# A change to a kernel

A Trainium2 kernel in raw Bass. Each change is traced through the code before it is run; then its result is given, and at the end why.

## The inputs

From the reference program:

~~~python
kernel_name = 'mk_flamingo_gated_d2_seqx_r4_cf8d42'
~~~

The reference program's inputs, by name, type and shape:

~~~text
x: float32 [16, 112, 256]
ctx_1024: float32 [16, 375, 256]
mask_BxS2_bk0: bool [16, 375]
g_xattn: float32 [2]
g_ffn: float32 [2]
L0_xattn_kv_gate: float32 []
L0_xattn_gamma_media: float32 [256]
L0_xattn_beta_media: float32 [256]
L0_xattn_gamma_lat: float32 [256]
L0_xattn_beta_lat: float32 [256]
L0_xattn_Wq: float32 [256, 512]
L0_xattn_Wk: float32 [256, 512]
L0_xattn_Wv: float32 [256, 512]
L0_xattn_Wout: float32 [512, 256]
L0_ffn_gate_w: float32 [8, 256]
L0_ffn_w1: float32 [8, 512, 256]
L0_ffn_w2: float32 [8, 256, 512]
L0_ffn_w3: float32 [8, 512, 256]
L1_xattn_g1: float32 [256]
L1_xattn_b1: float32 [256]
L1_xattn_g2: float32 [256]
L1_xattn_b2: float32 [256]
L1_xattn_Wq: float32 [256, 1024]
L1_xattn_Wkv: float32 [256, 2048]
L1_xattn_Wout: float32 [1024, 256]
L1_ffn_w1: float32 [1024, 256]
L1_ffn_conv_w: float32 [1024, 1, 3]
L1_ffn_conv_b: float32 [1024]
L1_ffn_w2: float32 [256, 1024]
~~~

## The kernel

This version passes the check below. Parts that the changes do not touch are left out, as marked.

~~~python
from contextlib import ExitStack
import concourse.bass as bass
from concourse import mybir
F32 = mybir.dt.float32
F16 = mybir.dt.float16
BF16 = mybir.dt.bfloat16
U8 = mybir.dt.uint8
ALU = mybir.AluOpType
ACT = mybir.ActivationFunctionType
AX = mybir.AxisListType
NSEQ, TOK, DIM = 16, 112, 256
CTX = 375
CT, CP = 3, 125
KEYS = TOK + CTX
KW = 488
KB = 2
HEADS, HD = 8, 64
PAIRS = 4
EXPERTS, EB = 8, 4
FB = 8
CHUNK = 512
WSCALE = 64.0
# ... lines 23 to 30 left out
MOE_CHUNKS = 6
L1_Q = MOE0 + EXPERTS * MOE_CHUNKS
L1_K, L1_V, L1_O = L1_Q + 4, L1_Q + 8, L1_Q + 12
CHUNKS = L1_Q + 16
SHIFT = 2
FFN_WORDS = (KB * FB * 128 + FB * DIM) // 2
# ... lines 37 to 46 stand in the diff
HALVES = {"M": 2 * EXPERTS}
class Iteration:
    def __init__(self, n, like):
# ... lines 50 to 55 stand in the diff
        self.units = sum(UNITS[s] for s in "AB" if s in self.on)
    def at(self, per, local=0):
        if isinstance(self.n, int):
            past = {s: min(max(self.n - OFFSET[s], 0), NSEQ) for s in per}
# ... lines 60 to 65 stand in the diff
        return self.at(X1_PER, self.x1.index(task) + local)
    def seq(self, stage):
# ... lines 68 to 70 left out
    def pair_group(self, pair):
        if "A" in self.on:
            if pair < PAIRS:
# ... lines 74 to 136 stand in the diff
        def sb(name, shape, dt=F32):
            return stack.enter_context(nc.sbuf_tensor(name, shape, dt))
        def ps(name):
            return stack.enter_context(nc.psum_tensor(name, [128, 512], F32))
        def sem(name):
            return stack.enter_context(nc.semaphore(name))
        W = sb("weights", [128, CHUNKS * CHUNK + FFN_WORDS])
        WH = W[:].bitcast(F16)
        ffn0 = CHUNKS * 2 * CHUNK
# ... lines 146 to 152 stand in the diff
        router = sb("router", [128, KB, EXPERTS])
        idf = sb("identity_f32", [128, 128])
        idh = sb("identity_f16", [128, 128], F16)
# ... lines 156 to 164 left out
        kv = {0: sb("kv_A", [128, KB, 2, 512], F16), 1: sb("kv_B", [128, KB, 2, 512], F16)}
        latq = sb("latents_A", [128, KB, 2, TOK], F16)
        kT = sb("keys", [128, 2, 2, KW], F16)
# ... lines 168 to 174 stand in the diff
        rmin = sb("score_min", [128, 2])
# ... lines 176 to 182 stand in the diff
        xm = sb("x_M", [TOK, DIM])
        xb = sb("x_B", [TOK, DIM])
        xf = sb("x_F", [TOK, DIM])
        xn = sb("x_normed", [TOK, DIM])
        bn = sb("bn_stats", [128, 4, 6])
        mv = {s: sb(f"mean_var_{s}", [128, 4, 2]) for s in "PBMF"}
# ... lines 189 to 196 stand in the diff
        sh = sb("route_shifted", [TOK, 2, EXPERTS])
        gk = sb("route_keep", [TOK, 2, EXPERTS])
        s2 = sb("logits_without_first", [TOK, EXPERTS])
        rsc = sb("route_scalars", [TOK, 8])
        dw = sb("dense_weights", [TOK, EXPERTS])
        hpad = sb("ffn_hidden_padded", [128, 4, TOK + 2])
# ... lines 203 to 212 stand in the diff
        bS, bT, bO, bK, bV, bH, bX0, bX1 = (ps(n) for n in (
            "bank_scores", "bank_turn", "bank_out", "bank_keys", "bank_values", "bank_hidden",
            "bank_x0", "bank_x1"))
        bT16 = bT[:].bitcast(F16)[:, 0:2 * 4 * TOK].rearrange("p (a t c) -> p a t c", a=2, t=4)
        bX1h = bX1[:].bitcast(F16)
        consts_set = sem("consts_set")
        zeros_set = sem("zeros_set")
        vectors_loaded = sem("vectors_loaded")
        gates_ready = sem("gates_ready")
        gates_scaled = sem("gates_scaled")
        w_loaded = [sem(f"weights_loaded_{i}") for i in range(3)]
        w_hi, w_split = sem("weights_hi"), sem("weights_split")
        raw_loaded = [sem(f"ffn_raw_loaded_{i}") for i in range(3)]
        raw_used = sem("ffn_raw_used")
        wsum_ready, wsum_spread, ffn_w_ready = sem("wsum_ready"), sem("wsum_spread"), sem("ffn_w_ready")
        p_loaded, b_loaded = sem("p_loaded"), sem("b_loaded")
        stored = sem("stored")
        stats_ready = {s: sem(f"stats_ready_{s}") for s in "PBMF"}
        rstd_ready = {s: sem(f"rstd_ready_{s}") for s in "PBMF"}
# ... lines 232 to 238 stand in the diff
        scores_ready, scores_masked = sem("scores_ready"), sem("scores_masked")
        probs_ready, probs_split = sem("probs_ready"), sem("probs_split")
        probs_turned, turned_copied = sem("probs_turned"), sem("turned_copied")
        values_summed = sem("values_summed")
        out_normed, o_hi, x1_ready = sem("out_normed"), sem("o_hi"), sem("x1_ready")
        moe_hi, moe_ready = sem("moe_hi"), sem("moe_ready")
        route_shifted, route_exp = sem("route_shifted"), sem("route_exp")
        up_ready, tanh_ready = sem("up_ready"), sem("tanh_ready")
        gated, act_split = sem("gated"), sem("act_split")
        x0_filled, x0_drained = sem("x0_filled"), sem("x0_drained")
        x1_filled, x1_drained = sem("x1_filled"), sem("x1_drained")
        xq_ready = sem("xq_ready")
        conv_begun, conv_done, ffn_tanh, ffn_act = (
            sem("conv_begun"), sem("conv_done"), sem("ffn_tanh"), sem("ffn_act"))
        rate_ready, q2_ready, out_ready = sem("rate_ready"), sem("q2_ready"), sem("out_ready")
        def w(chunk, part, col, n):
            at = (2 * chunk + part) * CHUNK + col
            return WH[:, at:at + n]
        def layer_chunks(layer, group):
# ... lines 258 to 263 stand in the diff
                between(n)
                body(Iteration(n, n))
            with eng.Fori(LOOP[0], LOOP[1]) as n:
                body(Iteration(n, LOOP[0]))
            for n in range(LOOP[1], LAST):
                body(Iteration(n, n))
# ... lines 270 to 276 stand in the diff
                b = it.seq("P")
                sp.wait_ge(x1_ready, it.at({"A": 1}, 1 if "A" in it.on else 0))
                if "B" in it.on:
                    sp.wait_ge(x1_drained, it.x1_at(("b_turn", KB - 1)))
                elif it.like > 0:
                    before = Iteration(it.n - 1, it.like - 1)
                    sp.wait_ge(x1_drained, before.x1_at(("p_turn", KB - 1)))
                sp.dma_start(xa[:], x_in[b]).then_inc(p_loaded, 16)
                sp.dma_start(ctxb[0:CP], ctx_in[b].rearrange("(t p) d -> p t d", p=CP)).then_inc(p_loaded, 16)
                sp.dma_start(mask8[:], mask_in[b].to_broadcast([TOK, CTX])).then_inc(p_loaded, 16)
            def load_b(it):
                b = it.seq("B")
                before = Iteration(it.n - 1, it.like - 1 if isinstance(it.n, int) else it.like)
                last = ("p_turn", KB - 1) if "P" in before.on else ("b_turn", KB - 1)
                sp.wait_ge(x1_drained, before.x1_at(last))
# ... lines 292 to 317 left out
        def _(pool):
# ... lines 319 to 333 left out
            def rstd(stage, it, cols, twice):
# ... lines 335 to 339 left out
                if twice:
# ... lines 341 to 346 left out
                    pool.tensor_scalar(r[:, 4:5], r[:, 4:5], LN_EPS, None, ALU.add)
                    pool.drain()
                    pool.tensor_tensor(r[:, 4:5], r[:, 4:5], minus_half[:, 0:1], ALU.pow)
                    pool.drain()
# ... lines 351 to 358 stand in the diff
                        elif name in ("m_norm", "f_norm"):
                            rstd(name[0].upper(), it, 1, False)
# ... lines 361 to 367 stand in the diff
                            pool.wait_ge(zeros_set, 1)
# ... lines 369 to 383 stand in the diff
                    act_e.activation(w(c, 0, 0, CHUNK), W[:, (c + SHIFT) * CHUNK:(c + SHIFT + 1) * CHUNK],
                                     ACT.Copy, scale=WSCALE).then_inc(w_hi, 1)
            def split_experts():
                with act_e.Fori(0, EXPERTS) as e:
                    for i in range(MOE_CHUNKS):
                        c = e * MOE_CHUNKS + (MOE0 + i)
                        act_e.wait_ge(w_split, c - (SHIFT - 1))
                        act_e.activation(WH[:, bass.ds(c * (2 * CHUNK), CHUNK)],
                                         W[:, bass.ds((c + SHIFT) * CHUNK, CHUNK)],
                                         ACT.Copy, scale=WSCALE).then_inc(w_hi, 1)
# ... lines 394 to 403 left out
            def turned_copy(it, k):
                act_e.wait_ge(probs_turned, it.at(UNITS, k + 1))
                act_e.wait_ge(values_summed, it.at(UNITS, k))
                act_e.activation(PT[:, :, :, 0:TOK], bT16, ACT.Copy).then_inc(turned_copied, 1)
            def exp(it, k):
                layer, group, _ = it.group_of(k)
                g = layer + group
# ... lines 411 to 417 stand in the diff
                    p = task[1]
                    act_e.wait_ge(x0_filled, it.x0_at(task))
                    act_e.wait_ge(scores_ready, it.at(UNITS, 2 * p - 2))
                    for h in range(2):
                        r = slice(64 * h, 64 * h + 64)
                        last = act_e.activation(qT[r, p % 2, h, 0, 0:TOK], bX0[r, 0:TOK], ACT.Copy,
                                                scale=-0.125 / WSCALE)
                    last.then_inc(q_hi, 1)
                elif name == "k":
                    p = task[1]
                    act_e.wait_ge(k_ready, it.at(PAIR, p + 1))
                    act_e.wait_ge(scores_ready, it.at(UNITS, 2 * p - 2))
                    act_e.activation(kT[:, p % 2, 0, :], bK[:, 0:KW], ACT.Copy, scale=1 / WSCALE)\
                        .then_inc(k_hi, 1)
                elif name == "v":
                    p = task[1]
                    act_e.wait_ge(v_ready, it.at(PAIR, p + 1))
                    act_e.wait_ge(values_summed, it.at(UNITS, 2 * p - 2))
                    act_e.activation(vN[:, p % 2, 0], bV[:].rearrange("p (t d) -> p t d", t=4), ACT.Copy,
                                     scale=1 / WSCALE).then_inc(v_hi, 1)
# ... lines 438 to 474 stand in the diff
                                                scale=vec[:, V_CONVW + b:V_CONVW + b + 1],
                                                bias=vec[:, V_CONVB + b:V_CONVB + b + 1])
                    last.then_inc(conv_begun, 1)
                elif name == "f_act":
                    j = task[1]
                    act_e.wait_ge(conv_done, it.at({"F": 2}, j + 1))
                    act_e.activation(hpad[:, :, 1:TOK + 1], hact[:, 4 * j:4 * j + 4, :], ACT.Tanh, scale=0.5)\
# ... lines 482 to 488 stand in the diff
                        part(it, task)
# ... lines 490 to 493 left out
        def _(pe):
            pe.wait_ge(consts_set, 2)
            pe.wait_ge(zeros_set, 1)
            def proj_q(it, p):
                layer, group, j = it.pair_group(p)
                wq, _, _, _, step = layer_chunks(layer, group)
# ... lines 500 to 508 left out
            def proj_k(it, p):
                layer, group, j = it.pair_group(p)
                _, wk, _, _, step = layer_chunks(layer, group)
# ... lines 512 to 519 left out
            def proj_v(it, p):
                layer, group, j = it.pair_group(p)
                _, _, wv, _, step = layer_chunks(layer, group)
# ... lines 523 to 533 left out
            def scores(it, k):
                p, h = k // 2, k % 2
                pe.wait_ge(x0_drained, it.x0_at(("q", p)))
                pe.wait_ge(k_split, it.at(PAIR, p + 1))
                pe.wait_ge(scores_masked, it.at(UNITS, k))
                for n, (a, b) in enumerate(PASSES):
                    last = pe.matmul(bS[:, 0:KW], qT[:, p % 2, h, a, :], kT[:, p % 2, b, :],
                                     start=n == 0, stop=n == 2)
                last.then_inc(scores_ready, 1)
            def turn_probs(it, k):
                pe.wait_ge(probs_split, it.at(UNITS, k + 1))
# ... lines 545 to 551 stand in the diff
                p, h = k // 2, k % 2
                pe.wait_ge(turned_copied, it.at(UNITS, k + 1))
                pe.wait_ge(v_split, it.at(PAIR, p + 1))
                if k % HEADS == 0:
                    pe.wait_ge(out_normed, it.at(GROUP, k // HEADS))
# ... lines 557 to 570 left out
            def part(it, task):
                name = task[0]
                if name in ("q", "k", "v"):
                    p = task[1]
                    layer, _, j = it.pair_group(p)
# ... lines 576 to 582 left out
                if name in ("p_turn", "b_turn"):
                    stage, kb = name[0].upper(), task[1]
# ... lines 585 to 589 left out
                elif name in ("p_lat", "b_lat", "m_turn"):
# ... lines 591 to 596 left out
                    last.then_inc(x1_filled, 1)
                elif name == "o_turn":
# ... lines 599 to 602 left out
                    last.then_inc(x1_filled, 1)
                elif name == "o_proj":
                    layer, group, _ = group_of_task(it, task[1])
                    wo = layer_chunks(layer, group)[3]
# ... lines 607 to 613 stand in the diff
                elif name == "m_gate":
                    pe.wait_ge(x0_drained, it.x0_at(task, 0))
                    pe.wait_ge(x1_drained, it.x1_at(("m_turn",)))
                    for kb in range(KB):
                        last = pe.matmul(bX0[0:TOK, 0:EXPERTS], xmF[:, kb, :], router[:, kb, :],
                                         start=kb == 0, stop=kb == 1)
                    last.then_inc(x0_filled, 1)
                elif name == "m_up":
                    h = task[1]
                    e = h // 2
                    if h == 0:
                        pe.wait_ge(moe_ready, it.at({"M": 1}, 1))
                    pe.wait_ge(gated, it.at(HALVES, h))
                    first = MOE0 + MOE_CHUNKS * e
# ... lines 628 to 637 left out
                elif name == "m_down":
# ... lines 639 to 641 left out
                    first = MOE0 + MOE_CHUNKS * e + 4
# ... lines 643 to 649 stand in the diff
                elif name == "f_turn":
                    pe.wait_ge(xq_ready, it.at({"F": 1}, 1))
                    pe.matmul(bX1[:, 256:256 + TOK], fs[:, 2:3].to_broadcast([TOK, 128]), idf[0:TOK, 0:TOK],
                              start=True, stop=True)
                    for kb in range(KB):
                        last = pe.transpose(bX1h[:, TOK * kb:TOK * kb + TOK], xqh[:, 128 * kb:128 * kb + 128],
                                            idh[0:TOK, 0:TOK])
                    last.then_inc(x1_filled, 1)
# ... lines 658 to 675 left out
                elif name == "f_down":
# ... lines 677 to 680 left out
                    last.then_inc(x1_filled, 1)
            def between(n):
# ... lines 683 to 686 left out
                if n == 3:
# ... lines 688 to 690 left out
                    pe.wait_ge(w_split, CHUNKS)
# ... lines 692 to 717 stand in the diff
                dve.scalar_tensor_tensor(lo, raw, WSCALE, hi, ALU.mult, ALU.subtract).then_inc(w_split, 1)
# ... lines 719 to 766 left out
            def mask_scores(it, k):
# ... lines 768 to 771 left out
                dve.tensor_tensor_reduce(out=S[0:TOK, k % 2, 0:KEYS], in0=bS[0:TOK, 0:KEYS],
                                         in1=mask[layer][:, 0:KEYS], scale=1.0, scalar=3.0e38,
                                         op0=ALU.add, op1=ALU.min,
# ... lines 775 to 784 stand in the diff
                dve.wait_ge(values_summed, it.at(UNITS, k + 1))
                dve.reciprocal(rinv[0:TOK, :], rsum[0:TOK, layer + group, :])
                dve.drain()
                dve.tensor_tensor(wide[0:TOK, :].rearrange("p (h d) -> p h d", h=HEADS),
                                  bO[0:TOK, :].rearrange("p (h d) -> p h d", h=HEADS),
# ... lines 790 to 795 left out
            def norm_kv(it, stage, x):
# ... lines 797 to 814 left out
                dve.tensor_scalar(xn[:], x[:], mv[stage][0:TOK, CT, 0:1], r[0:TOK, CT:CT + 1],
                                  ALU.subtract, ALU.mult).then_inc(norm_ready[stage], 1)
            def norm_x(it, stage, x):
                stats(stage, x, 0).then_inc(stats_ready[stage], 1)
# ... lines 819 to 825 stand in the diff
                dve.drain()
                for i, (s, v) in enumerate(((lg, v1), (s2, v2))):
                    dve.tensor_reduce(v, s[:], AX.X, ALU.max)
                    dve.drain()
                    dve.scalar_tensor_tensor(rk[:, i, :], s[:], v, rev[:], ALU.is_equal, ALU.mult)
                    dve.drain()
                    dve.tensor_reduce(rsc[:, 2 + i:3 + i], rk[:, i, :], AX.X, ALU.max)
                    dve.drain()
                    dve.tensor_scalar(one[:, i, :], rk[:, i, :], rsc[:, 2 + i:3 + i], None, ALU.is_equal)
                    dve.tensor_scalar(gk[:, i, :], lg[:], -1.0, v, ALU.mult, ALU.max)
                    last = dve.tensor_scalar(sh[:, i, :], lg[:], v, 0.0, ALU.subtract, ALU.min)
                    if i == 0:
                        dve.drain()
                        dve.scalar_tensor_tensor(s2[:], one[:, 0, :], -3.0e38, lg[:], ALU.mult, ALU.add)
                        dve.drain()
                dve.drain()
                for i in range(2):
                    dve.tensor_tensor(gk[:, i, :], gk[:, i, :], lg[:], ALU.max)
# ... lines 844 to 849 stand in the diff
                dve.scalar_tensor_tensor(rk[:, 1, :], gk[:, 1, :], 0.0, sh[:, 1, :], ALU.is_ge, ALU.mult)
                dve.drain()
                dve.scalar_tensor_tensor(gk[:, 1, :], one[:, 0, :], 0.5, rk[:, 1, :], ALU.is_lt, ALU.mult,
                                         accum_out=rsc[:, 5:6])
                dve.drain()
                dve.reciprocal(rsc[:, 6:8], rsc[:, 4:6])
                dve.drain()
                dve.tensor_scalar(dw[:], one[:, 0, :], rsc[:, 6:7], None, ALU.mult)
                dve.drain()
                dve.scalar_tensor_tensor(dw[:], one[:, 1, :], rsc[:, 7:8], dw[:], ALU.mult, ALU.add)
                dve.drain()
                dve.tensor_scalar(dw[:], dw[:], tgs[0:TOK, 2:3], None, ALU.mult)
                dve.drain()
            def quantise(dst, src, scale_col, tmp):
                dve.tensor_scalar(tmp, src, scale_col, ROUND, ALU.mult, ALU.add)
                dve.drain()
                return dve.tensor_scalar(dst, tmp, ROUND, None, ALU.subtract)
            def part(it, task):
# ... lines 868 to 882 left out
                elif name == "v":
                    p = task[1]
                    dve.wait_ge(v_hi, it.at(PAIR, p + 1))
                    dve.scalar_tensor_tensor(vN[:, p % 2, 1].rearrange("p t d -> p (t d)"), bV[:], 1 / WSCALE,
                                             vN[:, p % 2, 0].rearrange("p t d -> p (t d)"),
                                             ALU.mult, ALU.subtract).then_inc(v_split, 1)
                elif name == "p_norm":
                    norm_kv(it, "P", xa)
                elif name == "b_norm":
                    dve.tensor_copy(xb[:], xm[:])
                    dve.drain()
                    norm_kv(it, "B", xb)
                elif name == "m_norm":
                    norm_x(it, "M", x1).then_inc(norm_ready["M"], 1)
# ... lines 897 to 935 stand in the diff
                    if task[1] == "F":
                        dve.wait_ge(stored, it.at({"F": 16}, 0))
                    dve.scalar_tensor_tensor(dst[:], bX1[0:TOK, 0:DIM], tgs[0:TOK, g:g + 1], src[:],
                                             ALU.mult, ALU.add).then_inc(x1_drained, 1)
                    dve.drain()
# ... lines 941 to 960 stand in the diff
                    dve.wait_ge(x0_filled, it.x0_at(task))
                    dve.scalar_tensor_tensor(xm[:], bX0[0:TOK, 0:DIM], dw[:, e:e + 1], (x1 if e == 0 else xm)[:],
                                             ALU.mult, ALU.add).then_inc(x0_drained, 1)
                    dve.drain()
                elif name == "f_norm":
# ... lines 966 to 969 left out
                    dve.tensor_scalar(fs[:, 0:1], fs[:, 0:1], QMIN_SCALE, None, ALU.max)
                    dve.drain()
                    dve.reciprocal(fs[:, 1:2], fs[:, 0:1])
                    dve.tensor_scalar(fs[:, 2:3], fs[:, 0:1], qfac[0:TOK, 0:1], None, ALU.mult)
# ... lines 974 to 983 stand in the diff
                    dve.drain()
                elif name == "f_up":
                    j = task[1]
                    dve.wait_ge(x1_filled, it.x1_at(task))
# ... lines 988 to 993 stand in the diff
                            b = 4 * j + i
                            c = V_CONVW + FB * tap + b
                            last = dve.scalar_tensor_tensor(hact[:, b, :], hpad[:, i, tap:tap + TOK], vec[:, c:c + 1],
                                                            hact[:, b, :], ALU.mult, ALU.add)
# ... lines 998 to 1000 left out
                elif name == "f_act":
                    j = task[1]
                    dve.wait_ge(ffn_tanh, it.at({"F": 2}, j + 1))
                    dve.scalar_tensor_tensor(hact[:, 4 * j:4 * j + 4, :], hpad[:, :, 1:TOK + 1], 1.0,
                                             hact[:, 4 * j:4 * j + 4, :], ALU.add, ALU.mult).then_inc(ffn_act, 1)
# ... lines 1006 to 1019 left out
                elif name == "f_rate":
                    dve.wait_ge(x1_filled, it.x1_at(task))
                    dve.tensor_copy(rate[:], bX1[:, 0:TOK]).then_inc(x1_drained, 1)
# ... lines 1023 to 1028 left out
                    dve.tensor_scalar(q2T, hact[:], ROUND, None, ALU.subtract).then_inc(q2_ready, 1)
                elif name == "f_down":
                    dve.wait_ge(x1_filled, it.x1_at(task))
                    dve.scalar_tensor_tensor(xf[:], bX1[0:TOK, 0:DIM], fs[:, 5:6], xf[:], ALU.mult, ALU.add)\
                        .then_inc(x1_drained, 1)
# ... lines 1034 to 1044 stand in the diff
                    if 2 <= k <= it.units + 1 and (k - 2) % HEADS == HEADS - 1:
                        norm_out(it, k - 2)
            every_iteration(dve, body, between)
def kernel(x, ctx_1024, mask_BxS2_bk0, g_xattn, g_ffn, L0_xattn_kv_gate, L0_xattn_gamma_media,
# ... lines 1049 to 1074 left out
    vectors = np.concatenate(
# ... lines 1076 to 1078 left out
    gates = np.concatenate([arr(g_xattn), arr(g_ffn), arr(L0_xattn_kv_gate).reshape(1)]).reshape(1, 5)
# ... lines 1080 to 1092 left out
~~~

## The check

Each version is built for the chip and then run in the instruction-level simulator with its race detector on. The run must end, and the outputs must be finite and agree with the reference within bounds. A version can fail by a data race, a semaphore race, a deadlock, NaN or inf, wrong values, a read of memory that it has not written, or a refusal by the build. The simulator fills memory that was never written with NaN and refuses most reads of bytes that still belong to an earlier tile.

## Change 1, to the kernel above

~~~diff
--- before.py
+++ after.py
@@ -37,10 +37,11 @@
 V_GAMMA, V_BETA, V_GLAT, V_BLAT = 0, 2, 4, 6
 V_CONVW, V_CONVB = 16, 16 + 3 * FB
 NVEC = V_CONVB + FB
+V_GATED = NVEC
 OFFSET = {"P": 0, "A": 1, "M": 2, "B": 3, "F": 4}
 LOOP = (5, 16)
 LAST = NSEQ + OFFSET["F"]
-SLOTS = 26
+SLOTS = 29
 UNITS = {"A": HEADS, "B": 2 * HEADS}
 PAIR = {"A": PAIRS, "B": 2 * PAIRS}
 GROUP = {"A": 1, "B": 2}
@@ -50,6 +51,7 @@
         self.n, self.like = n, like
         self.on = {s for s, o in OFFSET.items() if o <= like < o + NSEQ}
         self.tasks = timeline(self.on)
+        self.lead = lead_of(self.on)
         flat = [t for slot in self.tasks for t in slot]
         self.x0 = [t for t in flat if t[0] in ("q", "m_gate", "m_down")]
         self.x1 = [t for t in flat if t[0] in X1_TASKS]
@@ -60,6 +62,12 @@
             return max(0, sum(k * past[s] for s, k in per.items()) + local)
         slope = sum(per.values())
         return self.n * slope + (local - sum(k * OFFSET[s] for s, k in per.items()))
+    def taken_up(self):
+        before = []
+        for slot in self.tasks:
+            yield ([t for t in before if t[0] == "m_up"],
+                   [t for t in before if t[0] not in NORMS + ("m_up",)] + [t for t in slot if t[0] in NORMS])
+            before = slot
     def x0_at(self, task, local=1):
         return self.at(X0_PER, self.x0.index(task) + local)
     def x1_at(self, task, local=1):
@@ -74,63 +82,62 @@
                 return 0, 0, pair
             pair -= PAIRS
         return 1, pair // PAIRS, pair % PAIRS
+NORMS = ("p_norm", "m_norm", "b_norm", "f_norm")
 X1_TASKS = ("p_turn", "p_lat", "b_turn", "b_lat", "o_turn", "o_proj", "m_turn",
             "f_turn", "f_up", "f_max", "f_rate", "f_down")
 X0_PER = {"A": PAIRS, "B": 2 * PAIRS, "M": 1 + EXPERTS}
 X1_PER = {"P": 3, "B": 3 + 2, "A": 2, "M": 1, "F": 2 + 7}
+def lead_of(on):
+    return 7 if "B" in on and "A" not in on else 1
 def timeline(on):
-    slots = [[] for _ in range(SLOTS + 2)]
+    lead = lead_of(on)
+    slots = [[] for _ in range(SLOTS)]
     def put(slot, *task):
         slots[slot].append(task)
-    pairs = sum(PAIR[s] for s in "AB" if s in on)
-    early = "A" not in on
+    if "F" in on:
+        put(0, "o_turn", "F")
+        put(2, "o_proj", "F")
     if "M" in on:
         put(0, "m_norm")
-        put(0 if early else 1, "m_turn")
+        put(1, "m_turn")
+    if "B" in on:
+        put(3, "b_norm")
+        for kb in range(KB):
+            put(4 + kb, "b_turn", kb)
+        put(6, "b_lat")
+    for p in range(sum(PAIR[s] for s in "AB" if s in on)):
+        put(lead + 2 * p - 1, "q", p)
+        put(lead + 2 * p - 1, "k", p)
+        put(lead + 2 * p + 2, "v", p)
+    if "M" in on:
+        put(3, "m_gate")
+        put(5, "m_route")
+        for h in range(2 * EXPERTS):
+            put(4 + 21 * h // 16, "m_up", h)
+        for e in range(EXPERTS):
+            put((8 + 21 * (2 * e + 1) // 16) // 2 * 2 - 1, "m_down", e)
     if "F" in on:
-        put(0 if early else 1, "o_turn", "F")
-        put(0 if early else 2, "o_proj", "F")
-        put(0 if early else 2, "f_norm")
+        put(7, "f_norm")
+        put(8, "f_turn")
+        for j, (up, top) in enumerate(((10, 16), (15, 23))):
+            put(up, "f_up", j)
+            put(up + 1, "f_conv", j)
+            put(up + 3, "f_act", j)
+            put(top, "f_max", j)
+        put(25, "f_rate")
+        put(27, "f_down")
+    if "A" in on:
+        put(12, "o_turn", "A")
+        put(13, "o_proj", "A")
     if "B" in on:
-        put(0 if early else 3, "b_norm")
+        first = lead + (HEADS if "A" in on else 0)
+        put(first + HEADS + 3, "o_turn", "B")
+        put(first + HEADS + 5, "o_proj", "B")
+    if "P" in on:
+        put(16, "p_norm")
         for kb in range(KB):
-            put(0 if early else 4 + kb, "b_turn", kb)
-        put(0 if early else 6, "b_lat")
-    for p in range(pairs):
-        slot = 2 * p - 1 if p else 0
-        put(slot, "q", p)
-        put(slot, "k", p)
-        put(slot + 1 if p else 0, "v", p)
-    if "M" in on:
-        put(2, "m_gate")
-        for h in range(2 * EXPERTS):
-            slot = 3 + h * 21 // 16
-            put(slot, "m_up", h)
-            if h % 2 == 0 and h:
-                put(slot, "m_down", h // 2 - 1)
-        put(24, "m_down", EXPERTS - 1)
-    if "F" in on:
-        put(4, "f_turn")
-        put(6, "f_up", 0)
-        put(8, "f_act", 0)
-        put(9, "f_up", 1)
-        put(10, "f_max", 0)
-        put(12, "f_act", 1)
-        put(14, "f_max", 1)
-        put(16, "f_rate")
-        put(18, "f_down")
-    if "A" in on:
-        put(11, "o_turn", "A")
-        put(12, "o_proj", "A")
-    if "B" in on:
-        first = HEADS if "A" in on else 0
-        put(first + HEADS + 3, "o_turn", "B")
-        put(first + HEADS + 4, "o_proj", "B")
-    if "P" in on:
-        put(13, "p_norm")
-        for kb in range(KB):
-            put(14 + kb, "p_turn", kb)
-        put(16, "p_lat")
+            put(17 + kb, "p_turn", kb)
+        put(21, "p_lat")
     return slots
 def build(nc, x_in, ctx_in, mask_in, weights_in, ffn_in, vectors_in, router_in, gates_in, out):
     with ExitStack() as stack:
@@ -146,7 +153,7 @@
         w_up = WH[:, ffn0:ffn0 + KB * FB * 128].rearrange("p (k c) -> p k c", k=KB)
         w_down = WH[:, ffn0 + KB * FB * 128:ffn0 + KB * FB * 128 + FB * DIM].rearrange(
             "p (k c) -> p k c", k=FB)
-        vec = sb("vectors", [128, NVEC])
+        vec = sb("vectors", [128, NVEC + 2 * KB])
         gates = sb("gates", [128, 5])
         tgate = sb("tanh_gates", [128, 4])
         tgs = sb("tanh_gates_unscaled", [128, 4])
@@ -168,7 +175,7 @@
         vN = sb("values", [128, 2, 2, 4, 128], F16)
         qT = sb("queries", [128, 2, 2, 2, 128], F16)
         S = sb("scores", [128, 2, KEYS + 1])
-        PR = sb("probs", [128, 2, 512], F16)
+        PR = sb("probs", [128, 2, 2, 512], F16)
         PT = sb("probs_turned", [128, 2, 4, 128], F16)
         mask = {0: sb("mask_A", [TOK, KEYS + 1], BF16), 1: sb("mask_B", [TOK, KEYS + 1], BF16)}
         mask8 = sb("mask_bytes", [TOK, CTX], U8)
@@ -176,7 +183,7 @@
         rsum = sb("prob_sums", [128, 3, HEADS])
         rinv = sb("prob_sum_inverse", [128, HEADS])
         wide = sb("wide", [128, 512])
-        oT = sb("heads_turned", [128, 2, 4, 128], F16)
+        oT = sb("heads_turned", [128, 2, 4, TOK], F16)
         ctxb = sb("context", [128, CT, DIM])
         xa = sb("x_A", [TOK, DIM])
         x1 = sb("x_after_A", [TOK, DIM])
@@ -189,8 +196,8 @@
         rs = {s: sb(f"rstd_{s}", [128, 6]) for s in "PBMF"}
         xmF = sb("moe_in_f32", [128, KB, TOK])
         xmT = sb("moe_in", [128, 2, KB, TOK], F16)
-        act = sb("moe_hidden_f32", [128, 2 * TOK])
-        aT = sb("moe_hidden", [128, 2, EB, 128], F16)
+        act = xmF[:].rearrange("p k t -> p (k t)")
+        aT = sb("moe_hidden", [128, 2, EB, TOK], F16)
         lg = sb("logits", [TOK, EXPERTS])
         rk = sb("route_ranks", [TOK, 2, EXPERTS])
         one = sb("route_onehot", [TOK, 2, EXPERTS])
@@ -203,10 +210,11 @@
         hact = sb("ffn_hidden", [128, FB, TOK])
         q2T = hpad[:].rearrange("p a b -> p (a b)").bitcast(F16)[:, 0:FB * TOK].rearrange(
             "p (k t) -> p k t", k=FB)
-        xqT = sb("ffn_in_quantised", [128, KB, TOK], F16)
         rate = sb("ffn_rate", [128, TOK])
         fs = sb("ffn_scalars", [TOK, 8])
-        xqh = sb("x_quantised", [TOK, DIM], F16)
+        hact16 = hact[:].rearrange("p a b -> p (a b)").bitcast(F16)
+        xqh = hact16[0:TOK, 8 * TOK:8 * TOK + DIM]
+        xqT = hact16[:, 12 * TOK:12 * TOK + KB * TOK].rearrange("p (k t) -> p k t", k=KB)
         hact_flat = hact[:].rearrange("p a b -> p (a b)")
         kvb_flat = kv[1][:].rearrange("p a b c -> p (a b c)").bitcast(F32)
         staging = [hact_flat[:, 0:CHUNK], kvb_flat[:, 0:CHUNK], kvb_flat[:, CHUNK:2 * CHUNK]]
@@ -232,7 +240,6 @@
         norm_ready = {s: sem(f"norm_ready_{s}") for s in "PBM"}
         kv_hi = {0: sem("kv_hi_A"), 1: sem("kv_hi_B")}
         kv_ready = {0: sem("kv_ready_A"), 1: sem("kv_ready_B")}
-        lat_ready = {0: sem("lat_ready_A"), 1: sem("lat_ready_B")}
         k_ready, k_hi, k_split = sem("k_ready"), sem("k_hi"), sem("k_split")
         v_ready, v_hi, v_split = sem("v_ready"), sem("v_hi"), sem("v_split")
         q_hi = sem("q_hi")
@@ -258,6 +265,9 @@
             if layer == 0:
                 return L0_Q, L0_K, L0_V, L0_O, 1
             return L1_Q + group, L1_K + group, L1_V + group, L1_O + 2 * group, 2
+        def latents_of(layer):
+            keys = kv[layer][:, :, :, 0:TOK]
+            return [(latq, V_GLAT), (keys, V_GATED)] if layer == 0 else [(keys, 8 + V_GLAT)]
         PASSES = ((0, 0), (0, 1), (1, 0))
         def every_iteration(eng, body, between):
             for n in range(LOOP[0]):
@@ -270,7 +280,7 @@
         block = stack.enter_context(nc.Block())
         @block.sync
         def _(sp):
-            sp.dma_start(vec[:], vectors_in).then_inc(vectors_loaded, 16)
+            sp.dma_start(vec[:, 0:NVEC], vectors_in).then_inc(vectors_loaded, 16)
             sp.dma_start(gates[:], gates_in.to_broadcast([128, 5])).then_inc(vectors_loaded, 16)
             sp.dma_start(router[:], router_in).then_inc(vectors_loaded, 16)
             def load_p(it):
@@ -351,8 +361,8 @@
                     last = pool.tensor_tensor(r[:, c:c + 1], r[:, c:c + 1], r[:, 4:5], ALU.mult)
                 last.then_inc(rstd_ready[stage], 1)
             def body(it):
-                for slot in it.tasks:
-                    for task in slot:
+                for gates_of_slot, others in it.taken_up():
+                    for task in gates_of_slot + others:
                         name = task[0]
                         if name in ("p_norm", "b_norm"):
                             rstd(name[0].upper(), it, CT + 1, True)
@@ -361,7 +371,7 @@
                         elif name == "m_up":
                             h = task[1]
                             m0 = 2 * (h % 2)
-                            f = act[:].rearrange("p (m t) -> p m t", m=2)
+                            f = act.rearrange("p (m t) -> p m t", m=2)
                             made = pool.to_reg(it.at(HALVES, h + 1))
                             if h >= 2:
                                 multiplied = pool.to_reg(it.x0_at(("m_down", h // 2 - 1)))
@@ -369,15 +379,16 @@
                             if h >= 2:
                                 pool.wait_ge(x0_filled, multiplied)
                             pool.wait_ge(gated, made)
-                            pool.tensor_copy(aT[:, 0, m0:m0 + 2, 0:TOK], f)
+                            pool.tensor_copy(aT[:, 0, m0:m0 + 2], f)
                             pool.drain()
-                            pool.tensor_tensor(aT[:, 1, m0:m0 + 2, 0:TOK], f, aT[:, 0, m0:m0 + 2, 0:TOK],
+                            pool.tensor_tensor(aT[:, 1, m0:m0 + 2], f, aT[:, 0, m0:m0 + 2],
                                                ALU.subtract).then_inc(act_split, 1)
             every_iteration(pool, body, lambda n: None)
         @block.scalar
         def _(act_e):
             act_e.wait_ge(vectors_loaded, 48)
             act_e.activation(tgate[:], gates[:, 0:4], ACT.Tanh).then_inc(gates_ready, 1)
+            act_e.wait_ge(gates_scaled, 1)
             def split_weights(a, b):
                 for c in range(a, b):
                     act_e.wait_ge(w_split, max(0, c - SHIFT + 1))
@@ -411,7 +422,10 @@
                 act_e.wait_ge(scores_masked, it.at(UNITS, k + 1))
                 act_e.activation(S[0:TOK, k % 2, 0:KEYS], S[0:TOK, k % 2, 0:KEYS], ACT.Exp,
                                  bias=rmin[0:TOK, k % 2:k % 2 + 1], scale=-1.0,
-                                 accum_out=rsum[0:TOK, g, k % HEADS:k % HEADS + 1]).then_inc(probs_ready, 1)
+                                 accum_out=rsum[0:TOK, g, k % HEADS:k % HEADS + 1])
+                act_e.drain()
+                act_e.wait_ge(probs_turned, it.at(UNITS, k - 1))
+                act_e.activation(PR[0:TOK, k % 2, 0, 0:KEYS], S[0:TOK, k % 2, 0:KEYS], ACT.Copy).then_inc(probs_ready, 1)
             def part(it, task):
                 name = task[0]
                 if name == "q":
@@ -438,37 +452,40 @@
                 elif name in ("p_turn", "b_turn"):
                     layer, kb = int(name == "b_turn"), task[1]
                     stage = "PB"[layer]
-                    act_e.wait_ge(x1_drained, it.x1_at(task))
-                    act_e.activation(kv[layer][:, kb, 0, TOK:KEYS], wide[:, 0:CTX], ACT.Copy)\
-                        .then_inc(kv_hi[layer], 1)
+                    c = 8 * layer + kb
+                    act_e.wait_ge(x1_filled, it.x1_at(task))
+                    act_e.activation(kv[layer][:, kb, 0, TOK:KEYS], bX1[:, 0:CTX], ACT.Identity,
+                                     scale=vec[:, c + V_GAMMA:c + V_GAMMA + 1],
+                                     bias=vec[:, c + V_BETA:c + V_BETA + 1]).then_inc(kv_hi[layer], 1)
                 elif name in ("p_lat", "b_lat"):
                     layer = int(name == "b_lat")
                     stage = "PB"[layer]
-                    act_e.wait_ge(lat_ready[layer], it.at({stage: 1}, 1))
-                    lat = wide[:, 0:KB * TOK].rearrange("p (k t) -> p k t", k=KB)
-                    if layer == 0:
-                        gatedlat = wide[:, KB * TOK:2 * KB * TOK].rearrange("p (k t) -> p k t", k=KB)
-                        act_e.activation(latq[:, :, 0, :], lat, ACT.Copy)
-                        lat = gatedlat
-                    act_e.activation(kv[layer][:, :, 0, 0:TOK], lat, ACT.Copy).then_inc(kv_hi[layer], 1)
+                    act_e.wait_ge(x1_filled, it.x1_at(task))
+                    for dst, c in latents_of(layer):
+                        for kb in range(KB):
+                            last = act_e.activation(dst[:, kb, 0, :], bX1[:, TOK * kb:TOK * kb + TOK],
+                                                    ACT.Identity, scale=vec[:, c + kb:c + kb + 1],
+                                                    bias=vec[:, c + KB + kb:c + KB + kb + 1])
+                    last.then_inc(kv_hi[layer], 1)
                 elif name == "o_turn":
                     act_e.wait_ge(x1_filled, it.x1_at(task))
-                    act_e.activation(oT[:, 0, :, 0:TOK], bX1[:, 0:4 * TOK].rearrange("p (m t) -> p m t", m=4),
+                    act_e.activation(oT[:, 0], bX1[:, 0:4 * TOK].rearrange("p (m t) -> p m t", m=4),
                                      ACT.Copy).then_inc(o_hi, 1)
                 elif name == "m_turn":
-                    act_e.wait_ge(x1_drained, it.x1_at(task))
-                    act_e.activation(xmT[:, 0], xmF[:], ACT.Copy).then_inc(moe_hi, 1)
-                elif name == "m_gate":
+                    act_e.wait_ge(x1_filled, it.x1_at(task))
+                    act_e.activation(xmT[:, 0], bX1[:, 0:KB * TOK].rearrange("p (k t) -> p k t", k=KB),
+                                     ACT.Copy).then_inc(moe_hi, 1)
+                elif name == "m_route":
                     act_e.wait_ge(route_shifted, it.at({"M": 1}, 1))
                     act_e.activation(sh[:], sh[:], ACT.Exp).then_inc(route_exp, 1)
                 elif name == "m_up":
                     h = task[1]
                     act_e.wait_ge(up_ready, it.at(HALVES, h + 1))
                     act_e.wait_ge(act_split, it.at(HALVES, h))
-                    act_e.activation(act[:], bH[:, 0:2 * TOK], ACT.Tanh, scale=0.5 / WSCALE).then_inc(tanh_ready, 1)
-                elif name == "f_up":
+                    act_e.activation(act, bH[:, 0:2 * TOK], ACT.Tanh, scale=0.5 / WSCALE).then_inc(tanh_ready, 1)
+                elif name == "f_conv":
                     j = task[1]
-                    act_e.wait_ge(x1_drained, it.x1_at(task))
+                    act_e.wait_ge(x1_drained, it.x1_at(("f_up", j)))
                     for i in range(4):
                         b = 4 * j + i
                         last = act_e.activation(hact[:, b, :], hpad[:, i, 0:TOK], ACT.Identity,
@@ -482,7 +499,7 @@
                         .then_inc(ffn_tanh, 1)
             def body(it):
                 for s, slot in enumerate(it.tasks):
-                    k = s - 1
+                    k = s - 1 - it.lead
                     if 0 <= k < it.units:
                         exp(it, k)
                     for task in slot:
@@ -545,7 +562,7 @@
                 pe.wait_ge(turned_copied, it.at(UNITS, k))
                 for a in range(2):
                     for t in range(4):
-                        last = pe.transpose(bT16[:, a, t, :], PR[0:TOK, a, 128 * t:128 * t + 128],
+                        last = pe.transpose(bT16[:, a, t, :], PR[0:TOK, k % 2, a, 128 * t:128 * t + 128],
                                             idh[0:TOK, 0:TOK])
                 last.then_inc(probs_turned, 1)
             def sum_values(it, k):
@@ -607,7 +624,7 @@
                     n = 0
                     for m in range(4):
                         for a, b in PASSES:
-                            last = pe.matmul(bX1[:, 0:DIM], oT[:, a, m, :],
+                            last = pe.matmul(bX1[0:TOK, 0:DIM], oT[:, a, m, :],
                                              w(wo + m // 2, b, DIM * (m % 2), DIM), start=n == 0, stop=n == 11)
                             n += 1
                     last.then_inc(x1_filled, 1)
@@ -643,7 +660,7 @@
                     n = 0
                     for m in range(EB):
                         for a, b in PASSES:
-                            last = pe.matmul(bX0[:, 0:DIM], aT[:, a, m, :],
+                            last = pe.matmul(bX0[0:TOK, 0:DIM], aT[:, a, m, :],
                                              w(first + m // 2, b, DIM * (m % 2), DIM), start=n == 0, stop=n == 11)
                             n += 1
                     last.then_inc(x0_filled, 1)
@@ -692,26 +709,28 @@
                     pe.wait_ge(ffn_w_ready, 1)
             def body(it):
                 for s, slot in enumerate(it.tasks):
-                    k = s - 1
+                    k = s - 1 - it.lead
                     if 0 <= k < it.units:
                         scores(it, k)
+                    for task in slot:
+                        part(it, task)
                     if 2 <= k <= it.units + 1:
                         sum_values(it, k - 2)
-                    for task in slot:
-                        part(it, task)
                     if 1 <= k <= it.units:
                         turn_probs(it, k - 1)
             every_iteration(pe, body, between)
         @block.vector
         def _(dve):
-            for t in (qT, PR, PT, oT, aT, kv[0], kv[1]):
+            for t in (qT, PR, PT, kv[0], kv[1]):
                 dve.memset(t[:], 0.0)
             for m in (mask[0], mask[1], hpad):
                 last = dve.memset(m[:], 0.0)
             last.then_inc(zeros_set, 1)
             dve.wait_ge(gates_ready, 1)
             dve.wait_ge(consts_set, 2)
-            dve.tensor_scalar(tgs[:], tgate[:], 1 / WSCALE, None, ALU.mult).then_inc(gates_scaled, 1)
+            dve.tensor_scalar(tgs[:], tgate[:], 1 / WSCALE, None, ALU.mult)
+            dve.tensor_scalar(vec[:, V_GATED:V_GATED + 2 * KB], vec[:, V_GLAT:V_GLAT + 2 * KB], gates[:, 4:5],
+                              None, ALU.mult).then_inc(gates_scaled, 1)
             dve.drain()
             def split_chunk(raw, hi, lo, c):
                 dve.wait_ge(w_hi, c + 1)
@@ -775,10 +794,8 @@
                                          accum_out=rmin[0:TOK, k % 2:k % 2 + 1]).then_inc(scores_masked, 1)
             def split_probs(it, k):
                 dve.wait_ge(probs_ready, it.at(UNITS, k + 1))
-                dve.wait_ge(probs_turned, it.at(UNITS, k))
-                dve.tensor_copy(PR[0:TOK, 0, 0:KEYS], S[0:TOK, k % 2, 0:KEYS])
-                dve.drain()
-                dve.tensor_tensor(PR[0:TOK, 1, 0:KEYS], S[0:TOK, k % 2, 0:KEYS], PR[0:TOK, 0, 0:KEYS],
+                dve.wait_ge(probs_turned, it.at(UNITS, k - 1))
+                dve.tensor_tensor(PR[0:TOK, k % 2, 1, 0:KEYS], S[0:TOK, k % 2, 0:KEYS], PR[0:TOK, k % 2, 0, 0:KEYS],
                                   ALU.subtract).then_inc(probs_split, 1)
             def norm_out(it, k):
                 layer, group, _ = it.group_of(k)
@@ -819,7 +836,7 @@
                 dve.wait_ge(rstd_ready[stage], it.at({stage: 1}, 1))
                 return dve.tensor_scalar(xn[:], x[:], mv[stage][0:TOK, 0, 0:1], rs[stage][0:TOK, 0:1],
                                          ALU.subtract, ALU.mult)
-            def route(it, task):
+            def rank_experts(it, task):
                 v1, v2 = rsc[:, 0:1], rsc[:, 1:2]
                 dve.wait_ge(x0_filled, it.x0_at(task))
                 dve.tensor_copy(lg[:], bX0[0:TOK, 0:EXPERTS]).then_inc(x0_drained, 1)
@@ -844,6 +861,7 @@
                 dve.drain()
                 dve.scalar_tensor_tensor(gk[:], gk[:], JITTER, sh[:], ALU.mult, ALU.add)\
                     .then_inc(route_shifted, 1)
+            def weigh_experts(it):
                 dve.wait_ge(route_exp, it.at({"M": 1}, 1))
                 dve.scalar_tensor_tensor(rk[:, 0, :], gk[:, 0, :], 0.0, sh[:, 0, :], ALU.is_ge, ALU.mult,
                                          accum_out=rsc[:, 4:5])
@@ -897,39 +915,37 @@
                 elif name in ("p_turn", "b_turn"):
                     layer, kb = int(name == "b_turn"), task[1]
                     stage = "PB"[layer]
-                    dve.wait_ge(x1_filled, it.x1_at(task))
                     c = 8 * layer + kb
+                    dve.wait_ge(kv_hi[layer], it.at({stage: 3}, kb + 1))
                     dve.tensor_scalar(wide[:, 0:CTX], bX1[:, 0:CTX], vec[:, c + V_GAMMA:c + V_GAMMA + 1],
                                       vec[:, c + V_BETA:c + V_BETA + 1], ALU.mult, ALU.add).then_inc(x1_drained, 1)
-                    dve.wait_ge(kv_hi[layer], it.at({stage: 3}, kb + 1))
+                    dve.drain()
                     dve.tensor_tensor(kv[layer][:, kb, 1, TOK:KEYS], wide[:, 0:CTX],
                                       kv[layer][:, kb, 0, TOK:KEYS], ALU.subtract)
                     dve.drain()
                 elif name in ("p_lat", "b_lat"):
                     layer = int(name == "b_lat")
                     stage = "PB"[layer]
-                    dve.wait_ge(x1_filled, it.x1_at(task))
-                    for kb in range(KB):
-                        c = 8 * layer + kb
-                        last = dve.tensor_scalar(wide[:, TOK * kb:TOK * kb + TOK], bX1[:, TOK * kb:TOK * kb + TOK],
-                                                 vec[:, c + V_GLAT:c + V_GLAT + 1],
-                                                 vec[:, c + V_BLAT:c + V_BLAT + 1], ALU.mult, ALU.add)
+                    dve.wait_ge(kv_hi[layer], it.at({stage: 3}, 3))
+                    places = latents_of(layer)
+                    n = KB * TOK
+                    for i, (_, c) in enumerate(places):
+                        for kb in range(KB):
+                            at = n * i + TOK * kb
+                            last = dve.tensor_scalar(wide[:, at:at + TOK], bX1[:, TOK * kb:TOK * kb + TOK],
+                                                     vec[:, c + kb:c + kb + 1],
+                                                     vec[:, c + KB + kb:c + KB + kb + 1], ALU.mult, ALU.add)
                     last.then_inc(x1_drained, 1)
                     dve.drain()
-                    n = KB * TOK
-                    dve.tensor_scalar(wide[:, n:2 * n], wide[:, 0:n], gates[:, 4:5] if layer == 0 else 1.0,
-                                      None, ALU.mult).then_inc(lat_ready[layer], 1)
-                    dve.wait_ge(kv_hi[layer], it.at({stage: 3}, 3))
-                    lat = wide[:, 0:n].rearrange("p (k t) -> p k t", k=KB)
-                    if layer == 0:
-                        dve.tensor_tensor(latq[:, :, 1, :], lat, latq[:, :, 0, :], ALU.subtract)
-                        lat = wide[:, n:2 * n].rearrange("p (k t) -> p k t", k=KB)
-                    dve.tensor_tensor(kv[layer][:, :, 1, 0:TOK], lat, kv[layer][:, :, 0, 0:TOK],
-                                      ALU.subtract).then_inc(kv_ready[layer], 1)
+                    for i, (dst, _) in enumerate(places):
+                        last = dve.tensor_tensor(dst[:, :, 1, :],
+                                                 wide[:, n * i:n * i + n].rearrange("p (k t) -> p k t", k=KB),
+                                                 dst[:, :, 0, :], ALU.subtract)
+                    last.then_inc(kv_ready[layer], 1)
                 elif name == "o_turn":
                     dve.wait_ge(o_hi, it.at({"A": 1, "B": 1, "F": 1}, [t for t in it.x1 if t[0] == name].index(task) + 1))
-                    dve.tensor_tensor(oT[:, 1, :, 0:TOK], bX1[:, 0:4 * TOK].rearrange("p (m t) -> p m t", m=4),
-                                      oT[:, 0, :, 0:TOK], ALU.subtract).then_inc(x1_drained, 1)
+                    dve.tensor_tensor(oT[:, 1], bX1[:, 0:4 * TOK].rearrange("p (m t) -> p m t", m=4),
+                                      oT[:, 0], ALU.subtract).then_inc(x1_drained, 1)
                 elif name == "o_proj":
                     dve.wait_ge(x1_filled, it.x1_at(task))
                     dst, src, g = {"A": (x1, xa, 0), "B": (xb, xb, 1), "F": (xf, xb, 1)}[task[1]]
@@ -941,20 +957,22 @@
                     if task[1] == "A":
                         dve.memset(fs[:, 7:8], 0.0).then_inc(x1_ready, 1)
                 elif name == "m_turn":
-                    dve.wait_ge(x1_filled, it.x1_at(task))
+                    dve.wait_ge(moe_hi, it.at({"M": 1}, 1))
                     dve.tensor_copy(xmF[:], bX1[:, 0:KB * TOK].rearrange("p (k t) -> p k t", k=KB))\
                         .then_inc(x1_drained, 1)
-                    dve.wait_ge(moe_hi, it.at({"M": 1}, 1))
+                    dve.drain()
                     dve.tensor_tensor(xmT[:, 1], xmF[:], xmT[:, 0], ALU.subtract).then_inc(moe_ready, 1)
                 elif name == "m_gate":
-                    route(it, task)
+                    rank_experts(it, task)
+                elif name == "m_route":
+                    weigh_experts(it)
                 elif name == "m_up":
                     h = task[1]
                     n = 2 * TOK
                     dve.wait_ge(tanh_ready, it.at(HALVES, h + 1))
-                    dve.scalar_tensor_tensor(act[:], act[:], 1.0, bH[:, 0:n], ALU.add, ALU.mult)
-                    dve.drain()
-                    dve.scalar_tensor_tensor(act[:], act[:], 0.5 / (WSCALE * WSCALE), bH[:, n:2 * n],
+                    dve.scalar_tensor_tensor(act, act, 1.0, bH[:, 0:n], ALU.add, ALU.mult)
+                    dve.drain()
+                    dve.scalar_tensor_tensor(act, act, 0.5 / (WSCALE * WSCALE), bH[:, n:2 * n],
                                              ALU.mult, ALU.mult).then_inc(gated, 1)
                 elif name == "m_down":
                     e = task[1]
@@ -974,10 +992,10 @@
                     dve.drain()
                     dve.tensor_scalar(fs[:, 1:2], fs[:, 1:2], QMAX, None, ALU.mult)
                     dve.drain()
-                    quantise(xqh[:], xn[:], fs[:, 1:2], xn[:]).then_inc(xq_ready, 1)
+                    quantise(xqh, xn[:], fs[:, 1:2], xn[:]).then_inc(xq_ready, 1)
                 elif name == "f_turn":
                     dve.wait_ge(x1_filled, it.x1_at(task))
-                    dve.tensor_copy(xqT[:], bX1h[:, 0:KB * TOK].rearrange("p (k t) -> p k t", k=KB))
+                    dve.tensor_copy(xqT, bX1h[:, 0:KB * TOK].rearrange("p (k t) -> p k t", k=KB))
                     dve.tensor_copy(rate[:], bX1[:, 256:256 + TOK]).then_inc(x1_drained, 1)
                     dve.memset(hpad[:, :, 0:1], 0.0)
                     dve.memset(hpad[:, :, TOK + 1:TOK + 2], 0.0)
@@ -988,6 +1006,8 @@
                     dve.tensor_tensor(hpad[:, :, 1:TOK + 1], bX1[:, 0:4 * TOK].rearrange("p (m t) -> p m t", m=4),
                                       rate[:].rearrange("p (o t) -> p o t", o=1).to_broadcast([128, 4, TOK]),
                                       ALU.mult).then_inc(x1_drained, 1)
+                elif name == "f_conv":
+                    j = task[1]
                     dve.wait_ge(conv_begun, it.at({"F": 2}, j + 1))
                     for tap in (1, 2):
                         for i in range(4):
@@ -1034,11 +1054,13 @@
                     dve.drain()
                     dve.memset(fs[:, 7:8], 0.0).then_inc(out_ready, 1)
             def body(it):
-                for s, slot in enumerate(it.tasks):
-                    k = s - 1
+                for s, (gates_of_slot, others) in enumerate(it.taken_up()):
+                    k = s - 1 - it.lead
+                    for task in gates_of_slot:
+                        part(it, task)
                     if 0 <= k < it.units:
                         mask_scores(it, k)
-                    for task in slot:
+                    for task in others:
                         part(it, task)
                     if 0 <= k < it.units:
                         split_probs(it, k)
~~~

### Trace

1. The diff, in order.
- `V_GATED = 48`; `vec` widens from 48 to 52 columns. `SLOTS` 26 to 29.
- `Iteration` gains `lead` and `taken_up`, which hands DVE and Pool the previous slot's `m_up` tasks first, then its other tasks, then this slot's norms.
- `timeline` is rewritten; `lead` is 7 when B runs without A.
- `PR` gains a parity axis; `oT` and `aT` shrink to TOK columns; `act` aliases `xmF`; `xqh` and `xqT` alias `hact`.
- `lat_ready` goes; `latents_of` comes in.
- `gates_scaled` moves to the gated-vector instruction, and ACT waits on it.
- ACT now writes the hi halves straight from `bX1` (turns, latents, `m_turn`) and `PR` hi. DVE waits on `kv_hi`/`moe_hi` instead.
- `m_route` and `f_conv` are split off. PE runs parts before `sum_values`. Matmul outputs are cut to `[0:TOK]`.

2. `vec`: NVEC = 16+24+8 = 48. The DMA fills 0:48; DVE fills 48:52 from 4:8 times `gates[:, 4:5]`. `latents_of(0)` reads scale 48+kb and bias 50+kb, which are gated GLAT and BLAT. DVE's source bytes are loaded, since `gates_ready` follows ACT's `wait_ge(vectors_loaded, 48)`. ACT holds `wait_ge(gates_scaled, 1)`. Closed.

3. Does the last slot lose work, given that `taken_up` never yields slot 28's tasks? The latest task is `f_down` at 27, taken at 28. `m_down` 7 is at (8+19)//2*2-1 = 25. With A and B there are 24 units, so the last `norm_out` has k = 25, at s = 27. Nothing is lost.

4. `PR`: ACT copies unit k after `probs_turned >= k-1` units, so unit k-2, the previous user of that parity, is turned. DVE's `split_probs` waits on `probs_ready` and the same count. `S[k%2]` is rewritten two units later, after DVE itself waited on the earlier `probs_ready`. Closed.

5. `act` over `xmF`: both hold 224 floats. ACT's first tanh waits on `up_ready`. PE issued that `m_up` after `m_gate` (slot 3), and the Trainium skill states that matmuls complete in program order. DVE's own read of `xmF` ends in `moe_ready`, which PE awaits at h = 0. In the next iteration DVE rewrites `xmF` only after taking `m_down` 7. Pool's last split has to come before that matmul; the PE wait for it is in left-out lines.

6. `hact` aliases: `xqh` takes floats 448 to 575, `xqT` 672 to 783. `f_conv` 0 writes floats 0 to 447. `f_conv` 1 writes blocks 4 to 7, only after `x1_drained` of `f_up` 1, which follows the last PE read of `xqT`. No overlap is live.

7. `bX1` and `wide`: in the turns ACT waits on `x1_filled`, then DVE on `kv_hi`, `moe_hi` or `o_hi`, so the two engines do not share the bank at once. `wide` with A and B: `norm_out` comes at s = 11, 19 and 27; the matching `o_turn` is taken by DVE at 13, 21 and 1 of the next iteration. `p_turn` is taken at 18 and 19 (before that slot's `norm_out`) and `p_lat` at 22. No overwrite falls between.

8. Can the reordered `m_up` on DVE and Pool block? Loop iteration, A and B on, slot 7: Pool's h = 2 waits on `m_down` 0, which PE runs in slot 7 after `m_up` 3. `m_up` 3 needs `gated` 3, made by DVE first thing at s = 7. `m_down` 0 comes after q3 in `x0`; DVE drains q3 at s = 7 before `f_norm`. At slot 13, h = 6 waits on `m_down` 2 in the same way. B's first pair is p = 4 at slot 8, and `b_lat` (slot 6) is taken at s = 7, whose gate `m_up` 2 sits in slot 6 with q3 of A. q3 uses `latq`, ready since the previous iteration. The steady state flows.

9. The tail, n = 17: A is on for 1 to 16, so off; M is on for 2 to 17, so on; B and F are on. `lead` = 7. Slot 6 is filled in the order of the puts:
- `put(6, "b_lat")`;
- `put(lead + 2 * p - 1, "q", p)` with p = 0: slot 6; `k` 0 likewise;
- `put(4 + 21 * h // 16, "m_up", h)` with h = 2: 4+2 = 6.
So slot 6 holds b_lat, q0, k0, m_up 2, in that order.

10. What does each engine do there? PE and ACT go through a slot in list order. PE does `b_lat`, then `proj_q` and `proj_k` of pair 0, then `m_up` 2. With A off, `pair_group(0)` gives layer 1, so these projections read `kv[1]`, lo halves of the latents included. That lo half is written only by DVE's `dst[:, :, 1, :]` in `b_lat`, which raises `kv_ready[1]`. The wait ahead of `proj_q` and `proj_k` is in left-out lines; `kv_ready` exists for that readiness.

11. DVE at s = 7 is given `m_up` 2 in `gates_of_slot` and `b_lat` in `others`. It runs `for task in gates_of_slot` first, and `m_up` 2 begins with `dve.wait_ge(tanh_ready, it.at(HALVES, h + 1))`, count 3 within the iteration. That tanh is ACT's `m_up` 2, after ACT's q0 and k0 in slot 6. ACT's q0 waits on `x0_filled` for q0, a PE `proj_q` result; the tanh also waits on `up_ready` from PE's `m_up` 2, behind `proj_q` and `proj_k`.

12. The circle: PE's pair 0 needs `kv_ready[1]` from DVE `b_lat`; DVE `b_lat` stands behind DVE `m_up` 2; that needs ACT's tanh; ACT and PE both stand behind pair 0. Could DVE have taken `b_lat` earlier? No: slot 6 is taken up only at s = 7, and s = 6 takes slot 5. Could an earlier sequence's `kv_ready` satisfy PE? A cumulative count for this sequence would not be met, and any lower count would let PE read `kv[1]` unordered with its writer. n = 18 has no M, so this meets n = 17 only, on every schedule.

13. Remaining places: `bX0[0:TOK]` and `bX1[0:TOK]` match the 112-column stationary operands, and the shrunken `oT` and `aT` are fully written before use. `f_norm` rewrites `xn` after `b_lat` has been taken.

14. No earlier failure appears through n = 16. The forecast is a hang at n = 17, on every schedule, resting on an omitted but needed `kv_ready` wait ahead of the projections.

Verdict before the run: it deadlocks (chance of passing: 13 in 100).

### Result

The version deadlocked.

~~~text
DeadlockException: Deadlock detected!
simulate(): machine quiescent with 6 timeline(s) still parked — deadlock:
  Core 0: DVE waits for ACT, ACT waits for PE, PE waits for DVE.
  The program has branches, so an instruction said to be still to come may never run.
  Core 0: DVE is stuck at I-18652 (TensorScalarPtr, kernel.py:973): tanh_ready (Sem157) is 242 and must be >= 243. ACT I-3598 (Activation, kernel.py:485) would add 1, but comes 6 instructions after I-3590, where ACT is stuck; 13 more instructions would add to it.
  Core 0: ACT is stuck at I-3590 (EventSemaphore, just before kernel.py:437): x0_filled (Sem160) is 312 and must be >= 313. PE I-13154 (Matmult, kernel.py:522) would add 1, but comes 6 instructions after I-13148, where PE is stuck; 23 more instructions would add to it.
  Core 0: PE is stuck at I-13148 (EventSemaphore, just before kernel.py:522): kv_ready_B (Sem134) is 14 and must be >= 15. DVE I-18659 (TensorTensor, kernel.py:941) would add 1, but comes 6 instructions after I-18652, where DVE is stuck; 1 more instruction would add to it.
  Core 0: PL is stuck at I-1192 (EventSemaphore, just before kernel.py:382): x0_filled (Sem160) is 312 and must be >= 314. PE I-13154 (Matmult, kernel.py:522) would add 1, but comes 6 instructions after I-13148, where PE is stuck; 23 more instructions would add to it.
  Core 0: SP is stuck at I-179 (DMACopy, kernel.py:313): out_ready (Sem171) is 13 and must be >= 14. DVE I-19009 (Memset, kernel.py:1055) would add 1, but comes 263 instructions after I-18652, where DVE is stuck; 2 more instructions would add to it.
~~~

## Trying a fix

Step 12 found this circle: PE lacks `kv_ready_B` 15, ACT `x0_filled` 313 (q0), DVE `tanh_ready` 243 (16*15+3, `m_up` 2). Pair 0 must leave slot 6 for a later slot; `lead` 9 gives slot 8, where B's first pair stands beside A.

~~~diff
--- before.py
+++ after.py
@@ -89,5 +89,5 @@
 X1_PER = {"P": 3, "B": 3 + 2, "A": 2, "M": 1, "F": 2 + 7}
 def lead_of(on):
-    return 7 if "B" in on and "A" not in on else 1
+    return 9 if "B" in on and "A" not in on else 1
 def timeline(on):
     lead = lead_of(on)
~~~

PE and ACT now reach `m_up` 2 before pair 0, so DVE passes its gate and takes `b_lat` at s = 7. An even lead of 8 would put q0 before `m_down` 0 in slot 7, its drain behind `f_norm`. With 9, the last `norm_out` is at s = 27, within 29 slots, and B keeps its steady-state slots. The remaining risk is a fault in n = 17 to 19 that the hang hid. Chance of passing: 90 in 100.

The patched version passed the check.

The run confirms the cure in the simulator; the patched version was not run on a chip. "must leave slot 6" is too strong: a take-up that put `b_lat` before `m_up` 2 on DVE would also break the circle, though no run tried it. The patch adds no wait; it gives up the head start of two slots for pair 0 at n = 17 and 18. The reason given against a lead of 8 rests on a wait of `m_down` 0 for the drain of q0, which stands in left-out lines, and no run tried that lead.

## Why change 1 failed

Each engine waits in its own order, so a task taken ahead must not need work that stands behind a task it overtook. That rule follows from the message's parked engines and from `for task in gates_of_slot:`. Before the change, at n = 17, `b_lat` stood in slot 0 ahead of pair 0, `m_up` began in slot 3, and DVE took each slot in list order.

A chip would likely hang too (not run): the Trainium skill's page on debugging hangs names unsatisfiable semaphore waits as a cause.

The trace in hindsight. Steps 9 to 12 decided it, and they hold. In step 8, slot 13 is the slot of `m_down` 2; `m_up` 6 is put in slot 4 + 126 // 16 = 11 and Pool takes it at s = 12, which blocked nothing, since the run reached n = 17.

Step 12 rested on the left-out wait ahead of the projections, and the message settles it: PE is parked on `kv_ready_B`. Step 5's left-out PE wait on Pool's last split is not named by the message; the patched version keeps those lines and passes the race detector. Pool's park at 314 is on `m_down` 0, a consequence of the cycle.

To carry over. When an engine is made to take one kind of task ahead of others, list each engine's order for every mix of stages, the rare ones included, and look for a circle through the promoted task. A slot that a producer shares with its first consumer is one place to look, but a circle can also run across slots.
